# A change to a kernel

A Trainium2 kernel in raw Bass. Each change is traced through the code before it is run; then its result is given, and at the end why.

## The inputs

From the reference program:

~~~python
kernel_name = 'mk_adj_preln_d4_adj_64_ae8ba7'
~~~

The reference program's inputs, by name, type and shape:

~~~text
x: float32 [8192, 64]
adj: float32 [8192, 8192]
L0_gnn_W: float32 [2, 128, 64]
L1_gnn_t: float32 [1]
L2_gnn_W0: float32 [64, 64]
L2_gnn_b0: float32 [64]
L2_gnn_W1: float32 [64, 64]
L2_gnn_b1: float32 [64]
L2_gnn_W2: float32 [64, 64]
L2_gnn_b2: float32 [64]
L3_gnn_W: float32 [64, 64]
~~~

## The kernel

This version passes the check below. Parts that the changes do not touch are left out, as marked.

~~~python
from contextlib import ExitStack
import concourse.bass as bass
from concourse import mybir
F32 = mybir.dt.float32
I32 = mybir.dt.int32
ALU = mybir.AluOpType
ACT = mybir.ActivationFunctionType
AX = mybir.AxisListType.X
P = 128
D = 64
SW = 1024
NT = SW // P
NQ = 4
BANK = 512
NI = SW // BANK
SWEEPS = 7
EPS = 1e-5
F_CONST, B_CONST, R_CONST = 1.0, 0.1, 0.01
TINY = 1.1754944e-38
RSQRT_GUESS = float(0x5F3759DF)
TURNED = (1, 2)
BY_SQUARE = (4, 5, 6)
RING = 8
SQUARE = 32
def strip_of(k, s, T):
    return s if k in (1, 3, 5) else (T - 1) - s
def first_sweep(T, unit, post, turn):
    def block(kind, s, u, units=range(NQ)):
        for q in units:
            unit(kind, 1, s, u, q)
# ... lines 31 to 59 left out
HELD = (0, 1, 2, 3, 7)
def between(T, k, unit, post, turn):
    def some(d, units):
        for q in units:
            unit("diag", k, d, d, q)
    some(T - 3, (0,))
    post(k, T - 1)
    some(T - 3, (1, 2, 3))
    some(T - 2, (0, 1))
    some(T - 1, range(NQ))
    if k == 1:
        turn(2, 0)
    some(T - 2, (2, 3))
    post(k + 1, 0)
    some(T - 4, range(NQ))
def middle_sweep(T, k, unit, post, turn, degrees):
    for s in range(1, T):
        for u in range(s):
            for q in range(NQ):
                unit("shared", k, s, u, q)
                if s > 1 and u == 0 and q == 0:
                    post(k, s - 1)
                    if k == 2:
                        turn(2, s)
            if u == 0 and s == 1 and k == 2:
                turn(2, 1)
            if u == 0 and 3 <= s < T - 1:
                for q in range(NQ):
                    unit("diag", k, s - 3, s - 3, q)
        if k == 3 and s == 1:
            degrees()
def last_sweeps(T, unit, post):
    def block(kind, s, u, units=range(NQ)):
        for q in units:
            unit(kind, 6, s, u, q)
    block("shared", 1, 0)
    for s in range(2, T):
        block("shared", s, 0, (0,))
        post(6, s - 1)
        block("shared", s, 0, (1, 2, 3))
        for n in range(1, s):
            block("shared", s, n)
            if n == s - 1:
                block("diag", s - 2, s - 2)
            if s < T - 1 or n < s - 2:
                block("lower", n - 1, s - 1)
    block("lower", T - 4, T - 2, (0,))
    post(6, T - 1)
    block("lower", T - 4, T - 2, (1, 2, 3))
    block("lower", T - 3, T - 2)
    block("diag", T - 2, T - 2, (0, 1))
    block("lower", 0, T - 1)
# ... lines 112 to 118 left out
def graph_layers(nc, x, adj, wpairs, bias, eye, same, out):
    NTILES = x.shape[1]
    T = NTILES // NT
    assert adj.shape[0] == T * T * NQ and T == 8
    def strip(k, s):
        return strip_of(k, s, T)
    def nothing(*_):
        pass
    units = []
# ... lines 128 to 135 left out
    unit_no = {key: n for n, key in enumerate(units)}
    assert len(unit_no) == len(units)
    def done(key):
        return unit_no[key] + 1
    def block_done(kind, k, s, u):
        return done((kind, k, s, u, NQ - 1))
    def is_kept(key):
        return key[0] == "own" and key[2] in HELD
    loads = [key for key in units if not (key[0] == "diag" and key[1] == 1 and key[2] in HELD)]
    ring_loads = [key for key in loads if not is_kept(key)]
    ring_no = {key: n for n, key in enumerate(ring_loads)}
    kept_no = {key: n for n, key in enumerate(key for key in loads if is_kept(key))}
    def is_summed(key):
        kind, k, s, u, q = key
        return (k == 1 and (kind == "own" or kind == "shared" or (kind == "alone" and s > 0))
                or (kind, k, s) == ("shared", 2, T - 1))
    def is_squared(key):
        kind, k = key[:2]
        return (kind == "shared" and 3 <= k <= 6) or (kind == "diag" and k + 1 in BY_SQUARE)
    def only_squared(key):
        return is_squared(key) and not (key[0] == "shared" and key[1] in (3, 6))
    square_no = {key: n for n, key in enumerate(key for key in units if is_squared(key))}
    squares = list(square_no)
    eye_no = {key: n for n, key in enumerate(
        key for key in units if key[0] == "diag" and key[1] == 6)}
    folds = [key[:4] for key in units if key[4] == NQ - 1 and key[0] in ("diag", "lower")]
    fold_no = {key: n for n, key in enumerate(folds)}
    opened = [key[:4] for key in units if key[4] == 0 and key[0] in ("diag", "lower")]
    bank_of = {}
    for n, key in enumerate(opened):
        kind, k, s, u = key
# ... lines 167 to 173 left out
    for key in opened:
        before_in_bank[key] = in_bank.get(bank_of[key])
        in_bank[bank_of[key]] = key
    def kept_before(k, s):
        return (T - 1) * (k - 1) + s
    def strips_before(k, s):
        return T * (k - 1) + s
    def turns_before(k, s):
        return (T - 1) - s if k == 1 else T + s
    with ExitStack() as ctx:
        def sb(name, shape, dt=F32):
            return ctx.enter_context(nc.sbuf_tensor(name, shape, dt))
        def ps(name, shape):
            return ctx.enter_context(nc.psum_tensor(name, shape, F32))
        def sem(name):
            return ctx.enter_context(nc.semaphore(name))
        ring = sb("ring", [P, RING, 2, SW])
        extra = sb("extra", [P, NQ, 2, SW])
        vecs = sb("vecs", [P, NTILES, 2, D])
        resid = sb("resid", [P, NTILES, D])
        partial = sb("partial", [P, 2, T, BANK])
        row_sums = sb("row_sums", [P, 2, SW])
        row_fold = sb("row_fold", [P, SW])
        scratch = sb("scratch", [P, 3, BANK])
        sum_sb = sb("sum_sb", [P, BANK])
# ... lines 199 to 202 left out
        degree = sb("degree", [P, NTILES])
# ... lines 204 to 206 left out
        x_shift = dinv
# ... lines 208 to 212 left out
        weights = sb("weights", [P, SWEEPS + 2, P])
        bias_sb = sb("bias_sb", [P, 3, D])
        ident = sb("ident", [P, P])
# ... lines 216 to 218 left out
        turn_ps = ps("turn_ps", [P, BANK])
        post_ps = ps("post_ps", [P, BANK])
        banks = [sum_ps[0][:, :], sum_ps[1][:, :], shared_ps[0][:, 0, :], shared_ps[0][:, 1, :]]
        NW = 4
        x_loaded = [sem("x_loaded_first"), sem("x_loaded_second"), sem("x_loaded_rest")]
        w_loaded = sem("w_loaded")
        ring_landed = [sem(f"ring_landed{c}") for c in range(RING)]
        extra_landed = [sem(f"extra_landed{q}") for q in range(NQ)]
        unit_done = sem("unit_done")
        squared = sem("squared")
        eye_added = sem("eye_added")
        vec_ready = sem("vec_ready")
# ... lines 231 to 235 left out
        rows_added = sem("rows_added")
        rows_folded = sem("rows_folded")
# ... lines 238 to 240 left out
        deg_copied = sem("deg_copied")
# ... lines 242 to 246 left out
        turn_copied = sem("turn_copied")
# ... lines 248 to 251 left out
        out_stored = sem("out_stored")
        def after(eng, sem, count):
            if count > 0:
                eng.wait_ge(sem, count)
        def slot_of(key):
            kind, k, s, u, q = key
            if kind == "diag" and k == 1 and s in HELD:
                key = ("own", 1, s, s, q)
            if is_kept(key):
                return extra[:, q], extra_landed[q], 16 * (kept_no[key] // NQ + 1)
            n = ring_no[key]
            return ring[:, n % RING], ring_landed[n % RING], 16 * (n // RING + 1)
        def square_slot(key):
            return extra[:, square_no[key] % NQ]
        rows_at = {}
        rows_of = [[] for _ in range(T + 1)]
        for key in units:
# ... lines 269 to 277 left out
        block = ctx.enter_context(nc.Block())
        @block.sync
        def _(sp):
            first = slice((T - 1) * NT, T * NT)
            sp.dma_start(resid[:, first, :], x[:, first, :]).then_inc(x_loaded[0], 16)
            def wait_for_slot(last):
                if is_kept(last):
                    sp.wait_ge(unit_done, done(("diag", 1, last[2], last[2], last[4])))
                elif only_squared(last):
                    sp.wait_ge(squared, square_no[last] + 1)
                else:
                    sp.wait_ge(unit_done, done(last))
                if last in rows_at:
                    sp.wait_ge(rows_added, rows_at[last])
            for key in loads:
                kind, k, s, u, q = key
                row, col = (s, u) if k == 1 else (strip(k, s), strip(k, u))
                slot, landed, _ = slot_of(key)
                if is_kept(key):
                    if kept_no[key] >= NQ:
                        wait_for_slot(list(kept_no)[kept_no[key] - NQ])
                elif ring_no[key] >= RING:
                    wait_for_slot(ring_loads[ring_no[key] - RING])
                sp.dma_start(slot.rearrange("p b i -> p (b i)"),
                             adj[(row * T + col) * NQ + q]).then_inc(landed, 16)
        @block.gpsimd
        def _(pool):
            pool.wait_ge(w_loaded, 16 * NW)
            for key in eye_no:
                q = key[4]
                slot, landed, count = slot_of(key)
                pool.wait_ge(landed, count)
                for b in range(2):
                    cols = slice((2 * q + b) * P, (2 * q + b + 1) * P)
                    nc.gpsimd.tensor_tensor(slot[:, b, cols], slot[:, b, cols], ident[:, :],
                                            ALU.add).then_inc(eye_added, 1)
        @block.scalar
        def _(act):
            for n, (lo, hi) in enumerate(((T - 2, T - 1), (0, T - 2))):
                act.dma_start(resid[:, lo * NT:hi * NT, :], x[:, lo * NT:hi * NT, :]).then_inc(
                    x_loaded[n + 1], 16)
            def load_constants():
                act.dma_start(ident[:, :], eye).then_inc(w_loaded, 16)
                act.dma_start(weights[:, :, :], wpairs).then_inc(w_loaded, 16)
                act.dma_start(same_row[:, :], same).then_inc(w_loaded, 16)
                act.dma_start(bias_sb[:, :, :], bias).then_inc(w_loaded, 16)
            def by_tile(n, func, done_sem, to, **how):
                for t in range((T - 1 - n) * NT, (T - n) * NT):
                    col = {name: v[:, t:t + 1] for name, v in how.items()}
                    last = nc.scalar.activation(to(t), resid[:, t, :], func, **col)
                last.then_inc(done_sem, 1)
            def add_up(n):
                if n < 3:
                    act.wait_ge(x_loaded[n], 16)
                by_tile(n, ACT.Copy, x_summed, lambda t: unused[:, t, :], accum_out=x_sum)
            def copy_turned(k, s):
                to = partial[:, 0, s, :] if k == 1 else turned_sb[:, :]
                act.wait_ge(turned, turns_before(k, s) + 1)
                if k == 2:
                    after(act, post_done, strips_before(k, s))
                nc.scalar.activation(to, turn_ps[:, :], ACT.Copy).then_inc(turn_copied, 1)
            add_up(1)
            for n in range(1, T):
                if n + 1 < T:
                    add_up(n + 1)
                act.wait_ge(mean_ready, n)
                by_tile(n, ACT.Square, x_squared, lambda t: unused_2[t], bias=neg_mean, accum_out=x_dev)
                act.wait_ge(scale_ready, n)
                by_tile(n, ACT.Relu, vec_ready, lambda t: vecs[:, t, 0, :], bias=x_shift,
                        scale=x_scale)
                if n == 1:
                    load_constants()
                else:
                    copy_turned(1, T + 1 - n)
            def keep(s):
                act.wait_ge(unit_done, block_done("shared", 1, s, s - 1))
                nc.scalar.activation(partial[:, 1, s, :], shared_ps[s % 2][:, 1, :],
                                     ACT.Copy).then_inc(partial_kept, 1)
            def take_sum(s):
                act.wait_ge(unit_done, block_done("own", 1, s, s))
                after(act, post_done, s)
                nc.scalar.activation(sum_sb[:, :], shared_ps[s % 2][:, 0, :],
                                     ACT.Copy).then_inc(sum_copied, 1)
            def post(k, s):
                i = strip(k, s)
                z = post_ps[:, :].rearrange("p (t d) -> p t d", d=D)
                act.wait_ge(post_done, strips_before(k, s) + 1)
                if k == 2:
                    after(act, resid_kept, s)
                for h in range(2):
                    half = slice(h * NT // 2, (h + 1) * NT // 2)
                    tiles = slice(i * NT + half.start, i * NT + half.stop)
                    if k == 1:
                        nc.scalar.activation(vecs[:, tiles, 1, :], z[:, half], ACT.Tanh).then_inc(
                            vec_ready if h else vec_begun, 1)
                    else:
                        nc.scalar.activation(new_x[:, half, :], z[:, half], ACT.Tanh).then_inc(
                            tanh_ready, 1)
            copy_turned(1, 1)
# ... lines 377 to 383 left out
                copy_turned(2, s)
                post(2, s)
            for key in squares:
                m = square_no[key]
                slot, landed, count = slot_of(key)
                act.wait_ge(landed, count)
                act.wait_ge(unit_done, done(squares[m - NQ]) if m >= NQ else
                            block_done("diag", 1, T - 1, T - 1))
                nc.scalar.activation(square_slot(key), slot, ACT.Square).then_inc(squared, 1)
            for s in range(T):
                tiles = slice(strip(7, s) * NT, (strip(7, s) + 1) * NT)
                act.wait_ge(vec_ready, strips_before(SWEEPS + 1, s) + 1)
                act.dma_start(out[:, tiles, :], resid[:, tiles, :]).then_inc(out_stored, 16)
            act.wait_ge(out_stored, 16 * T)
        @block.tensor
        def _(pe):
            waited = {}
            def upto(sem, count):
                if count > waited.get(sem.name, 0):
                    waited[sem.name] = count
                    pe.wait_ge(sem, count)
            def vectors_of(k, col, q):
                if k == 1:
                    upto(vec_ready, T - col)
                    return
                p = [strip(k - 1, s) for s in range(T)].index(col)
                if q < NQ // 2:
                    upto(vec_begun, strips_before(k - 1, p) + 1)
                else:
                    upto(vec_ready, strips_before(k, p) + 1)
            def shared(k, s, u, q):
                key = ("shared", k, s, u, q)
                col = strip(k, u)
                to = shared_ps[s % 2]
                opens, closes = (u, q) == (0, 0), (u, q) == (s - 1, NQ - 1)
                slot, landed, count = slot_of(key)
                if opens and s > 2:
                    upto(partial_kept, kept_before(k, s - 2))
                elif opens and k > 1:
                    upto(partial_kept, kept_before(k - 1, T - 2 if s == 2 else T - 1))
                    upto(folded, fold_no["diag", k - 1, T - 1, T - 1] + 1)
                if opens and k == 1:
                    upto(sum_copied, s - 1)
                elif opens and (k, s) == (2, 1):
                    upto(sum_copied, T)
                vectors_of(k, col, q)
                vectors_of(k + 1, col, q)
                if only_squared(key):
                    upto(squared, square_no[key] + 1)
                else:
                    pe.wait_ge(landed, count)
                    if is_squared(key):
                        upto(squared, square_no[key] + 1)
                direct = square_slot(key) if only_squared(key) else slot
                srcs = ((direct, square_slot(key)) if k == 3 else
                        (square_slot(key), slot) if k == 6 else (direct, direct))
                for b in range(2):
                    for g in range(2):
                        first = opens and b == 0 and not (g == 0 and k == 1 and s == 1)
                        for i in range(NI):
                            last = nc.tensor.matmul(
                                to[i * D:(i + 1) * D, g, :],
                                vecs[:, col * NT + 2 * q + b, (k - 1 + g) % 2, :],
                                srcs[g][:, b, i * BANK:(i + 1) * BANK], start=first,
                                stop=closes and b == 1 and not (g == 0 and k == 1),
                                skip_group_check=True)
                last.then_inc(unit_done, 1)
            def single(key, k, bank, col, opens, closes):
                q = key[4]
                slot, landed, count = slot_of(key)
                vectors_of(k, col, q)
                if only_squared(key):
                    upto(squared, square_no[key] + 1)
                    slot = square_slot(key)
                elif key in eye_no:
                    upto(eye_added, 2 * eye_no[key] + 2)
                elif not (key[0] == "diag" and key[1] == 1 and key[2] in HELD):
                    pe.wait_ge(landed, count)
                for b in range(2):
                    for i in range(NI):
                        last = nc.tensor.matmul(
                            bank[i * D:(i + 1) * D, :], vecs[:, col * NT + 2 * q + b, (k - 1) % 2, :],
                            slot[:, b, i * BANK:(i + 1) * BANK], start=opens and b == 0,
                            stop=closes and b == 1, skip_group_check=True)
                last.then_inc(unit_done, 1)
            at = [0]
            def unit(kind, k, s, u, q):
                key = (kind, k, s, u, q)
                assert unit_no[key] == at[0]
                at[0] += 1
                if kind == "shared":
                    shared(k, s, u, q)
                elif kind in ("alone", "own"):
                    opens = s < 2 and (u, q) == (T - 1, 0)
                    single(key, 1, shared_ps[s % 2][:, 0, :], u, opens,
                           kind == "own" and q == NQ - 1)
                else:
                    if q == 0:
                        before = before_in_bank[key[:4]]
                        if before is not None:
                            upto(folded, fold_no[before] + 1)
                        if bank_of[key[:4]] >= 2:
                            upto(partial_kept, kept_before(k, T - 2))
                            if k == 1:
                                upto(sum_copied, T - 1)
                    single(key, k + 1, banks[bank_of[key[:4]]], strip(k, u), q == 0, q == NQ - 1)
            def turn(k, s):
                i = strip(k, s)
                n = turns_before(k, s)
                if n == 0:
                    pe.wait_ge(w_loaded, 16 * NW)
                vectors_of(k, i, 0)
                vectors_of(k, i, NQ - 1)
                upto(turn_copied, n)
                for t in range(NT // 2):
                    for c in range(2):
                        last = nc.tensor.matmul(
                            turn_ps[c * D:(c + 1) * D, t * P:(t + 1) * P],
                            vecs[:, i * NT + c * NT // 2 + t, (k - 1) % 2, :], ident[:, :],
                            start=True, stop=True)
                last.then_inc(turned, 1)
            def degrees():
                pe.wait_ge(rows_parted, T + 2)
                upto(turn_copied, 2 * T)
                nc.tensor.matmul(turn_ps[:, 0:T * SW // SQUARE], same_row[:, :],
                                 row_parts[:, 0:T, :].rearrange("p s c -> p (s c)"),
                                 start=True, stop=True).then_inc(deg_done, 1)
            def post(k, s):
                i = strip(k, s)
                src = sum_sb[:, :]
                if k == 1:
                    upto(sum_copied, s + 1)
                elif k == 7 or s == 0:
                    src = partial[:, (k - 1) % 2, i, :]
                    upto(folded, 1 + max(fold_no[key] for key in folds
                                         if key[1] == k - 1 and strip(k - 1, key[2]) == i))
                else:
                    upto(sum_ready, kept_before(k, s) - (T - 1))
                if k in TURNED:
                    upto(turn_copied, turns_before(k, s) + 1)
                upto(vec_ready, T + strips_before(k, s))
                terms = [(src, weights[:, k - 1, :])]
                if k in TURNED:
                    turned_rows = partial[:, 0, s, :] if k == 1 else turned_sb[:, :]
                    terms.append((turned_rows, weights[:, SWEEPS + k - 1, :]))
                to = post_ps[:, :].rearrange("p (c t d) -> p t c d", c=2, d=D)
                for t in range(NT // 2):
                    for n, (rows, w) in enumerate(terms):
                        last = nc.tensor.matmul(to[:, t], rows[:, t * P:(t + 1) * P], w,
                                                start=n == 0, stop=n == len(terms) - 1,
                                                skip_group_check=True)
                last.then_inc(post_done, 1)
            first_sweep(T, unit, post, turn)
            between(T, 1, unit, post, turn)
# ... lines 538 to 542 left out
        def _(dve):
            n_steps = [0]
            def then(ins):
                n_steps[0] += 1
                ins.then_inc(step, 1)
                dve.wait_ge(step, n_steps[0])
# ... lines 549 to 564 left out
            def norm(src, dst, half, dones, scale=None):
                total, mean, var, t, y = (small[:, c, half] for c in range(5))
                c1, c2 = cen[:, half, :], cen2[:, half, :]
                n = half.stop - half.start
                then(nc.vector.reduce_sum(total, src, AX))
                then(nc.vector.tensor_scalar(mean, total, 1.0 / D, None, ALU.mult))
                then(nc.vector.tensor_tensor(c1, src, spread(mean, n), ALU.subtract))
                then(nc.vector.tensor_tensor(c2, c1, c1, ALU.mult))
                then(nc.vector.reduce_sum(total, c2, AX))
                then(nc.vector.tensor_scalar(var, total, 1.0 / D, EPS, ALU.mult, ALU.add))
                rsqrt(y, var, t)
                if scale is not None:
                    then(nc.vector.tensor_tensor(y, y, scale, ALU.mult))
                for part, to, done_sem in ends(dst, half, dones):
                    y = small[:, 4, part]
                    nc.vector.scalar_tensor_tensor(
                        out=to, in0=cen[:, part, :], scalar=0.0, in1=spread(y, n // len(dones)),
                        op0=ALU.max, op1=ALU.mult).then_inc(done_sem, 1)
            KEPT = {2: 0, 3: T, 6: 2 * T}
            def post(k, s):
                i = strip(k, s)
                strip_tiles = slice(i * NT, (i + 1) * NT)
                x_strip = resid[:, strip_tiles, :]
                z = post_ps[:, :].rearrange("p (t d) -> p t d", d=D)
                if k != 2:
                    dve.wait_ge(post_done, strips_before(k, s) + 1)
                dve.wait_ge(vec_ready, strips_before(k + 1, s))
                if k in KEPT:
                    after(dve, resid_kept, KEPT[k] + s)
                if k == 7:
                    if s == 0:
                        dve.wait_ge(resid_kept, 3 * T)
                    then(nc.vector.tensor_tensor(cen[:, :, :], z, spread(dinv[:, strip_tiles]),
                                                 ALU.mult))
                    nc.vector.tensor_tensor(x_strip, x_strip, cen[:, :, :],
                                            ALU.add).then_inc(vec_ready, 1)
                elif s == T - 1:
                    update(k, s, slice(0, NT), z, (vec_begun, vec_ready))
                else:
                    update(k, s, slice(0, NT // 2), z, (vec_begun,))
                    update(k, s, slice(NT // 2, NT), z, (vec_ready,))
                if k in KEPT:
                    nc.vector.tensor_copy(x_strip, new_x[:, :, :]).then_inc(resid_kept, 1)
            def update(k, s, half, z, dones):
                n = half.stop - half.start
                first = strip(k, s) * NT
                tiles = slice(first + half.start, first + half.stop)
                x_i, h_i = resid[:, tiles, :], vecs[:, tiles, 0, :]
                m = n // len(dones)
                v_next = [vecs[:, first + half.start + c * m:first + half.start + (c + 1) * m,
                               k % 2, :] for c in range(len(dones))]
                new, c1, c2 = new_x[:, half, :], cen[:, half, :], cen2[:, half, :]
                z_all, z = z, z[:, half]
                if k == 2:
                    dve.wait_ge(tanh_ready, 2 * s + half.stop // (NT // 2))
                    then(nc.vector.tensor_tensor(new, new, x_i, ALU.add))
                    norm(new, v_next, half, dones)
# ... lines 622 to 641 left out
            def fold(kind, k, s, u):
# ... lines 643 to 648 left out
                if (kind, s) == ("diag", 0):
                    nc.vector.tensor_copy(to, bank).then_inc(folded, 1)
                    return
                dve.wait_ge(partial_kept, kept_before(k, s))
                nc.vector.tensor_tensor(to, bank, to, ALU.add).then_inc(folded, 1)
            def take_sum(k, s):
                i = strip(k, s)
                dve.wait_ge(unit_done, block_done("shared", k, s, s - 1))
                dve.wait_ge(post_done, strips_before(k, s))
                dve.wait_ge(folded, fold_no["diag", k - 1, T - 1 - s, T - 1 - s] + 1)
                nc.vector.tensor_tensor(sum_sb[:, :], shared_ps[s % 2][:, 0, :],
                                        partial[:, (k - 1) % 2, i, :], ALU.add).then_inc(sum_ready, 1)
            def keep(k, s):
                nc.vector.tensor_copy(partial[:, k % 2, strip(k, s), :],
                                      shared_ps[s % 2][:, 1, :]).then_inc(partial_kept, 1)
            def add_rows(key):
                of_strip = rows_of[key[2] if key[1] == 1 else T]
# ... lines 666 to 678 left out
            def fold_rows(s):
# ... lines 680 to 689 left out
                if s == T:
                    dve.wait_ge(rows_parted, T + 1)
                    nc.vector.tensor_tensor(row_parts[:, 0, :], row_parts[:, 0, :],
                                            row_parts[:, T, :], ALU.add).then_inc(rows_parted, 1)
            def copy_degrees():
                dve.wait_ge(deg_done, 1)
                squares_of = turn_ps[:, 0:T * SW // SQUARE].rearrange("p (t a) -> p t a", a=P // SQUARE)
                for a in range(P // SQUARE):
                    rows = slice(a * SQUARE, (a + 1) * SQUARE)
                    nc.vector.tensor_copy(degree[rows, :], squares_of[rows, :, a]).then_inc(
                        deg_copied, 1)
            def inverse_roots():
                deg, floor, y, t = (dtmp[:, c, :] for c in range(4))
                dve.wait_ge(deg_copied, P // SQUARE)
                then(nc.vector.tensor_scalar(deg, degree[:, :], 1.0, None, ALU.add))
                then(nc.vector.tensor_scalar(floor, deg, TINY, None, ALU.max))
                rsqrt(y, floor, t)
                then(nc.vector.scalar_tensor_tensor(out=dinv[:, :], in0=deg, scalar=0.0, in1=y,
                                                    op0=ALU.is_gt, op1=ALU.mult))
            def first_norm():
                tiles = slice((T - 1) * NT, T * NT)
                dve.wait_ge(x_loaded[0], 16)
                norm(resid[:, tiles, :], [vecs[:, tiles, 0, :]], slice(0, NT), (vec_ready,))
            def mean(n):
                tiles = slice((T - 1 - n) * NT, (T - n) * NT)
                dve.wait_ge(x_summed, n)
                nc.vector.tensor_scalar(neg_mean[:, tiles], x_sum[:, tiles], -1.0 / D, None,
                                        ALU.mult).then_inc(mean_ready, 1)
# ... lines 718 to 795 left out
def kernel(x, adj, L0_gnn_W, L1_gnn_t, L2_gnn_W0, L2_gnn_b0, L2_gnn_W1, L2_gnn_b1, L2_gnn_W2,
# ... lines 797 to 801 left out
    n = x.shape[0]
    t = n // SW
    a = {}
    a["x_rows"] = np.ascontiguousarray(np.asarray(x).reshape(n // P, P, D).transpose(1, 0, 2))
    a["adj_units"] = np.ascontiguousarray(
        np.asarray(adj).reshape(t, SW, t, NQ, 2, P).transpose(0, 2, 3, 5, 4, 1)).reshape(
            t * t * NQ, P, 2 * SW)
    w0 = np.asarray(L0_gnn_W)
    eye = np.eye(P, dtype=np.float32)
# ... lines 811 to 817 left out
        np.stack([np.asarray(b) for b in (L2_gnn_b0, L2_gnn_b1, L2_gnn_b2)]), (P, 3, D)))
    a["eye"] = eye
    a["same_rows"] = np.tile(eye[:SQUARE, :SQUARE], (P // SQUARE, P // SQUARE))
    nc = bacc.Bacc("TRN2", target_bir_lowering=False, num_devices=1)
    aps = [nc.dram_tensor(name, v.shape, mb.dt.float32, kind="ExternalInput").ap()
           for name, v in a.items()]
    out = nc.dram_tensor("out_rows", a["x_rows"].shape, mb.dt.float32, kind="ExternalOutput").ap()
    graph_layers(nc, *aps, out)
    r = run_bass_kernel_spmd(nc, [a], core_ids=[0])
    rows = r.results[0]["out_rows"]
    return np.ascontiguousarray(rows.transpose(1, 0, 2)).reshape(n, D)
~~~

## The check

Each version is built for the chip and then run in the instruction-level simulator with its race detector on. The run must end, and the outputs must be finite and agree with the reference within bounds. A version can fail by a data race, a semaphore race, a deadlock, NaN or inf, wrong values, a read of memory that it has not written, or a refusal by the build. The simulator fills memory that was never written with NaN and refuses most reads of bytes that still belong to an earlier tile.

## Change 1, to the kernel above

~~~diff
--- before.py
+++ after.py
@@ -20,7 +20,8 @@
 RSQRT_GUESS = float(0x5F3759DF)
 TURNED = (1, 2)
 BY_SQUARE = (4, 5, 6)
-RING = 8
+SLOTS = 13
+TWICE = (3, 6)
 SQUARE = 32
 def strip_of(k, s, T):
     return s if k in (1, 3, 5) else (T - 1) - s
@@ -63,6 +64,8 @@
         for q in units:
             unit("diag", k, d, d, q)
     some(T - 3, (0,))
+    if k in TWICE:
+        unit("again", k, T - 1, T - 2, NQ - 1)
     post(k, T - 1)
     some(T - 3, (1, 2, 3))
     some(T - 2, (0, 1))
@@ -72,11 +75,22 @@
     some(T - 2, (2, 3))
     post(k + 1, 0)
     some(T - 4, range(NQ))
+def twice(unit, k, s, u, q):
+    unit("shared", k, s, u, q)
+    if q > 0:
+        unit("again", k, s, u, q - 1)
+    elif u > 0:
+        unit("again", k, s, u - 1, NQ - 1)
+    elif s > 1:
+        unit("again", k, s - 1, s - 2, NQ - 1)
 def middle_sweep(T, k, unit, post, turn, degrees):
     for s in range(1, T):
         for u in range(s):
             for q in range(NQ):
-                unit("shared", k, s, u, q)
+                if k in TWICE:
+                    twice(unit, k, s, u, q)
+                else:
+                    unit("shared", k, s, u, q)
                 if s > 1 and u == 0 and q == 0:
                     post(k, s - 1)
                     if k == 2:
@@ -91,12 +105,15 @@
 def last_sweeps(T, unit, post):
     def block(kind, s, u, units=range(NQ)):
         for q in units:
-            unit(kind, 6, s, u, q)
+            if kind == "shared":
+                twice(unit, 6, s, u, q)
+            else:
+                unit(kind, 6, s, u, q)
     block("shared", 1, 0)
     for s in range(2, T):
-        block("shared", s, 0, (0,))
+        block("shared", s, 0, (0, 1))
         post(6, s - 1)
-        block("shared", s, 0, (1, 2, 3))
+        block("shared", s, 0, (2, 3))
         for n in range(1, s):
             block("shared", s, n)
             if n == s - 1:
@@ -104,8 +121,10 @@
             if s < T - 1 or n < s - 2:
                 block("lower", n - 1, s - 1)
     block("lower", T - 4, T - 2, (0,))
+    unit("again", 6, T - 1, T - 2, NQ - 1)
+    block("lower", T - 4, T - 2, (1,))
     post(6, T - 1)
-    block("lower", T - 4, T - 2, (1, 2, 3))
+    block("lower", T - 4, T - 2, (2, 3))
     block("lower", T - 3, T - 2)
     block("diag", T - 2, T - 2, (0, 1))
     block("lower", 0, T - 1)
@@ -139,25 +158,36 @@
         return unit_no[key] + 1
     def block_done(kind, k, s, u):
         return done((kind, k, s, u, NQ - 1))
-    def is_kept(key):
-        return key[0] == "own" and key[2] in HELD
-    loads = [key for key in units if not (key[0] == "diag" and key[1] == 1 and key[2] in HELD)]
-    ring_loads = [key for key in loads if not is_kept(key)]
-    ring_no = {key: n for n, key in enumerate(ring_loads)}
-    kept_no = {key: n for n, key in enumerate(key for key in loads if is_kept(key))}
     def is_summed(key):
         kind, k, s, u, q = key
         return (k == 1 and (kind == "own" or kind == "shared" or (kind == "alone" and s > 0))
                 or (kind, k, s) == ("shared", 2, T - 1))
     def is_squared(key):
         kind, k = key[:2]
-        return (kind == "shared" and 3 <= k <= 6) or (kind == "diag" and k + 1 in BY_SQUARE)
-    def only_squared(key):
-        return is_squared(key) and not (key[0] == "shared" and key[1] in (3, 6))
-    square_no = {key: n for n, key in enumerate(key for key in units if is_squared(key))}
-    squares = list(square_no)
+        return kind == "again" or (kind, k) in (("shared", 4), ("shared", 5)) or (
+            kind == "diag" and k + 1 in BY_SQUARE)
+    squares = [key for key in units if is_squared(key)]
+    square_no = {key: n for n, key in enumerate(squares)}
     eye_no = {key: n for n, key in enumerate(
         key for key in units if key[0] == "diag" and key[1] == 6)}
+    def load_of(key):
+        kind, k, s, u, q = key
+        if kind == "again":
+            return ("shared", k, s, u, q)
+        if kind == "diag" and k == 1 and s in HELD:
+            return ("own", 1, s, s, q)
+        return key
+    loads = [key for key in units if load_of(key) == key]
+    last_use = {load_of(key): key for key in units}
+    ROWS = SLOTS - 1
+    free_at = [-SLOTS + n for n in range(SLOTS - 1)] + [done(("diag", 2, T - 4, T - 4, NQ - 1))]
+    slot_no, landing, had_slot, loads_in = {}, {}, {}, [[] for _ in range(SLOTS)]
+    for key in loads:
+        slot_no[key] = c = free_at.index(min(free_at))
+        free_at[c] = done(last_use[key])
+        had_slot[key] = loads_in[c][-1] if loads_in[c] else None
+        loads_in[c].append(key)
+        landing[key] = 16 * len(loads_in[c])
     folds = [key[:4] for key in units if key[4] == NQ - 1 and key[0] in ("diag", "lower")]
     fold_no = {key: n for n, key in enumerate(folds)}
     opened = [key[:4] for key in units if key[4] == 0 and key[0] in ("diag", "lower")]
@@ -174,6 +204,13 @@
     for key in opened:
         before_in_bank[key] = in_bank.get(bank_of[key])
         in_bank[bank_of[key]] = key
+    def roles(kind, k):
+        if k not in TWICE:
+            return (0, 1)
+        return (0,) if (kind == "shared") == (k == 3) else (1,)
+    def role_done(k, g, s):
+        return max(block_done(kind, k, s, s - 1) for kind in ("shared", "again")
+                   if (kind, k, s, s - 1, 0) in unit_no and g in roles(kind, k))
     def kept_before(k, s):
         return (T - 1) * (k - 1) + s
     def strips_before(k, s):
@@ -187,12 +224,11 @@
             return ctx.enter_context(nc.psum_tensor(name, shape, F32))
         def sem(name):
             return ctx.enter_context(nc.semaphore(name))
-        ring = sb("ring", [P, RING, 2, SW])
-        extra = sb("extra", [P, NQ, 2, SW])
-        vecs = sb("vecs", [P, NTILES, 2, D])
+        slots = sb("slots", [P, SLOTS, 2, SW])
+        vecs = sb("vecs", [P, 2, NTILES, D])
         resid = sb("resid", [P, NTILES, D])
         partial = sb("partial", [P, 2, T, BANK])
-        row_sums = sb("row_sums", [P, 2, SW])
+        row_sums = slots[:, ROWS]
         row_fold = sb("row_fold", [P, SW])
         scratch = sb("scratch", [P, 3, BANK])
         sum_sb = sb("sum_sb", [P, BANK])
@@ -219,11 +255,11 @@
         turn_ps = ps("turn_ps", [P, BANK])
         post_ps = ps("post_ps", [P, BANK])
         banks = [sum_ps[0][:, :], sum_ps[1][:, :], shared_ps[0][:, 0, :], shared_ps[0][:, 1, :]]
-        NW = 4
+        NW = 3
         x_loaded = [sem("x_loaded_first"), sem("x_loaded_second"), sem("x_loaded_rest")]
+        eye_loaded = sem("eye_loaded")
         w_loaded = sem("w_loaded")
-        ring_landed = [sem(f"ring_landed{c}") for c in range(RING)]
-        extra_landed = [sem(f"extra_landed{q}") for q in range(NQ)]
+        slot_landed = [sem(f"slot_landed{c}") for c in range(SLOTS)]
         unit_done = sem("unit_done")
         squared = sem("squared")
         eye_added = sem("eye_added")
@@ -254,15 +290,9 @@
             if count > 0:
                 eng.wait_ge(sem, count)
         def slot_of(key):
-            kind, k, s, u, q = key
-            if kind == "diag" and k == 1 and s in HELD:
-                key = ("own", 1, s, s, q)
-            if is_kept(key):
-                return extra[:, q], extra_landed[q], 16 * (kept_no[key] // NQ + 1)
-            n = ring_no[key]
-            return ring[:, n % RING], ring_landed[n % RING], 16 * (n // RING + 1)
-        def square_slot(key):
-            return extra[:, square_no[key] % NQ]
+            key = load_of(key)
+            c = slot_no[key]
+            return slots[:, c], slot_landed[c], landing[key]
         rows_at = {}
         rows_of = [[] for _ in range(T + 1)]
         for key in units:
@@ -280,35 +310,28 @@
         def _(sp):
             first = slice((T - 1) * NT, T * NT)
             sp.dma_start(resid[:, first, :], x[:, first, :]).then_inc(x_loaded[0], 16)
-            def wait_for_slot(last):
-                if is_kept(last):
-                    sp.wait_ge(unit_done, done(("diag", 1, last[2], last[2], last[4])))
-                elif only_squared(last):
-                    sp.wait_ge(squared, square_no[last] + 1)
-                else:
-                    sp.wait_ge(unit_done, done(last))
-                if last in rows_at:
-                    sp.wait_ge(rows_added, rows_at[last])
             for key in loads:
                 kind, k, s, u, q = key
                 row, col = (s, u) if k == 1 else (strip(k, s), strip(k, u))
                 slot, landed, _ = slot_of(key)
-                if is_kept(key):
-                    if kept_no[key] >= NQ:
-                        wait_for_slot(list(kept_no)[kept_no[key] - NQ])
-                elif ring_no[key] >= RING:
-                    wait_for_slot(ring_loads[ring_no[key] - RING])
+                before = had_slot[key]
+                if before is not None:
+                    sp.wait_ge(unit_done, done(last_use[before]))
+                    if before in rows_at:
+                        sp.wait_ge(rows_added, rows_at[before])
+                elif slot_no[key] == ROWS:
+                    sp.wait_ge(rows_folded, T + 1)
                 sp.dma_start(slot.rearrange("p b i -> p (b i)"),
                              adj[(row * T + col) * NQ + q]).then_inc(landed, 16)
         @block.gpsimd
         def _(pool):
-            pool.wait_ge(w_loaded, 16 * NW)
+            pool.wait_ge(eye_loaded, 16)
             for key in eye_no:
                 q = key[4]
                 slot, landed, count = slot_of(key)
                 pool.wait_ge(landed, count)
                 for b in range(2):
-                    cols = slice((2 * q + b) * P, (2 * q + b + 1) * P)
+                    cols = slice(b * BANK + q * P, b * BANK + (q + 1) * P)
                     nc.gpsimd.tensor_tensor(slot[:, b, cols], slot[:, b, cols], ident[:, :],
                                             ALU.add).then_inc(eye_added, 1)
         @block.scalar
@@ -316,8 +339,8 @@
             for n, (lo, hi) in enumerate(((T - 2, T - 1), (0, T - 2))):
                 act.dma_start(resid[:, lo * NT:hi * NT, :], x[:, lo * NT:hi * NT, :]).then_inc(
                     x_loaded[n + 1], 16)
+            act.dma_start(ident[:, :], eye).then_inc(eye_loaded, 16)
             def load_constants():
-                act.dma_start(ident[:, :], eye).then_inc(w_loaded, 16)
                 act.dma_start(weights[:, :, :], wpairs).then_inc(w_loaded, 16)
                 act.dma_start(same_row[:, :], same).then_inc(w_loaded, 16)
                 act.dma_start(bias_sb[:, :, :], bias).then_inc(w_loaded, 16)
@@ -343,7 +366,7 @@
                 act.wait_ge(mean_ready, n)
                 by_tile(n, ACT.Square, x_squared, lambda t: unused_2[t], bias=neg_mean, accum_out=x_dev)
                 act.wait_ge(scale_ready, n)
-                by_tile(n, ACT.Relu, vec_ready, lambda t: vecs[:, t, 0, :], bias=x_shift,
+                by_tile(n, ACT.Relu, vec_ready, lambda t: vecs[:, 0, t, :], bias=x_shift,
                         scale=x_scale)
                 if n == 1:
                     load_constants()
@@ -368,7 +391,7 @@
                     half = slice(h * NT // 2, (h + 1) * NT // 2)
                     tiles = slice(i * NT + half.start, i * NT + half.stop)
                     if k == 1:
-                        nc.scalar.activation(vecs[:, tiles, 1, :], z[:, half], ACT.Tanh).then_inc(
+                        nc.scalar.activation(vecs[:, 1, tiles, :], z[:, half], ACT.Tanh).then_inc(
                             vec_ready if h else vec_begun, 1)
                     else:
                         nc.scalar.activation(new_x[:, half, :], z[:, half], ACT.Tanh).then_inc(
@@ -384,12 +407,12 @@
                 copy_turned(2, s)
                 post(2, s)
             for key in squares:
-                m = square_no[key]
                 slot, landed, count = slot_of(key)
-                act.wait_ge(landed, count)
-                act.wait_ge(unit_done, done(squares[m - NQ]) if m >= NQ else
-                            block_done("diag", 1, T - 1, T - 1))
-                nc.scalar.activation(square_slot(key), slot, ACT.Square).then_inc(squared, 1)
+                if key[0] == "again":
+                    act.wait_ge(unit_done, done(load_of(key)))
+                else:
+                    act.wait_ge(landed, count)
+                nc.scalar.activation(slot, slot, ACT.Square).then_inc(squared, 1)
             for s in range(T):
                 tiles = slice(strip(7, s) * NT, (strip(7, s) + 1) * NT)
                 act.wait_ge(vec_ready, strips_before(SWEEPS + 1, s) + 1)
@@ -411,8 +434,8 @@
                     upto(vec_begun, strips_before(k - 1, p) + 1)
                 else:
                     upto(vec_ready, strips_before(k, p) + 1)
-            def shared(k, s, u, q):
-                key = ("shared", k, s, u, q)
+            def shared(kind, k, s, u, q):
+                key = (kind, k, s, u, q)
                 col = strip(k, u)
                 to = shared_ps[s % 2]
                 opens, closes = (u, q) == (0, 0), (u, q) == (s - 1, NQ - 1)
@@ -426,25 +449,20 @@
                     upto(sum_copied, s - 1)
                 elif opens and (k, s) == (2, 1):
                     upto(sum_copied, T)
-                vectors_of(k, col, q)
-                vectors_of(k + 1, col, q)
-                if only_squared(key):
+                for g in roles(kind, k):
+                    vectors_of(k + g, col, q)
+                if is_squared(key):
                     upto(squared, square_no[key] + 1)
                 else:
                     pe.wait_ge(landed, count)
-                    if is_squared(key):
-                        upto(squared, square_no[key] + 1)
-                direct = square_slot(key) if only_squared(key) else slot
-                srcs = ((direct, square_slot(key)) if k == 3 else
-                        (square_slot(key), slot) if k == 6 else (direct, direct))
                 for b in range(2):
-                    for g in range(2):
+                    for g in roles(kind, k):
                         first = opens and b == 0 and not (g == 0 and k == 1 and s == 1)
                         for i in range(NI):
                             last = nc.tensor.matmul(
                                 to[i * D:(i + 1) * D, g, :],
-                                vecs[:, col * NT + 2 * q + b, (k - 1 + g) % 2, :],
-                                srcs[g][:, b, i * BANK:(i + 1) * BANK], start=first,
+                                vecs[:, (k - 1 + g) % 2, col * NT + 2 * q + b, :],
+                                slot[:, b, i * BANK:(i + 1) * BANK], start=first,
                                 stop=closes and b == 1 and not (g == 0 and k == 1),
                                 skip_group_check=True)
                 last.then_inc(unit_done, 1)
@@ -452,17 +470,16 @@
                 q = key[4]
                 slot, landed, count = slot_of(key)
                 vectors_of(k, col, q)
-                if only_squared(key):
+                if is_squared(key):
                     upto(squared, square_no[key] + 1)
-                    slot = square_slot(key)
                 elif key in eye_no:
                     upto(eye_added, 2 * eye_no[key] + 2)
-                elif not (key[0] == "diag" and key[1] == 1 and key[2] in HELD):
+                elif load_of(key) == key:
                     pe.wait_ge(landed, count)
                 for b in range(2):
                     for i in range(NI):
                         last = nc.tensor.matmul(
-                            bank[i * D:(i + 1) * D, :], vecs[:, col * NT + 2 * q + b, (k - 1) % 2, :],
+                            bank[i * D:(i + 1) * D, :], vecs[:, (k - 1) % 2, col * NT + 2 * q + b, :],
                             slot[:, b, i * BANK:(i + 1) * BANK], start=opens and b == 0,
                             stop=closes and b == 1, skip_group_check=True)
                 last.then_inc(unit_done, 1)
@@ -471,8 +488,8 @@
                 key = (kind, k, s, u, q)
                 assert unit_no[key] == at[0]
                 at[0] += 1
-                if kind == "shared":
-                    shared(k, s, u, q)
+                if kind in ("shared", "again"):
+                    shared(kind, k, s, u, q)
                 elif kind in ("alone", "own"):
                     opens = s < 2 and (u, q) == (T - 1, 0)
                     single(key, 1, shared_ps[s % 2][:, 0, :], u, opens,
@@ -491,16 +508,14 @@
                 i = strip(k, s)
                 n = turns_before(k, s)
                 if n == 0:
-                    pe.wait_ge(w_loaded, 16 * NW)
+                    pe.wait_ge(eye_loaded, 16)
                 vectors_of(k, i, 0)
                 vectors_of(k, i, NQ - 1)
                 upto(turn_copied, n)
                 for t in range(NT // 2):
-                    for c in range(2):
-                        last = nc.tensor.matmul(
-                            turn_ps[c * D:(c + 1) * D, t * P:(t + 1) * P],
-                            vecs[:, i * NT + c * NT // 2 + t, (k - 1) % 2, :], ident[:, :],
-                            start=True, stop=True)
+                    pair = vecs[:, (k - 1) % 2, i * NT + 2 * t:i * NT + 2 * t + 2, :]
+                    last = nc.tensor.transpose(turn_ps[:, t * P:(t + 1) * P],
+                                               pair.rearrange("p c d -> p (c d)"), ident[:, :])
                 last.then_inc(turned, 1)
             def degrees():
                 pe.wait_ge(rows_parted, T + 2)
@@ -512,6 +527,7 @@
                 i = strip(k, s)
                 src = sum_sb[:, :]
                 if k == 1:
+                    upto(w_loaded, 16 * NW)
                     upto(sum_copied, s + 1)
                 elif k == 7 or s == 0:
                     src = partial[:, (k - 1) % 2, i, :]
@@ -526,8 +542,11 @@
                 if k in TURNED:
                     turned_rows = partial[:, 0, s, :] if k == 1 else turned_sb[:, :]
                     terms.append((turned_rows, weights[:, SWEEPS + k - 1, :]))
-                to = post_ps[:, :].rearrange("p (c t d) -> p t c d", c=2, d=D)
+                to = post_ps[:, :].rearrange("p (t i) -> p t i", i=P)
                 for t in range(NT // 2):
+                    if k == 3:
+                        last = nc.tensor.transpose(to[:, t], src[:, t * P:(t + 1) * P], ident[:, :])
+                        continue
                     for n, (rows, w) in enumerate(terms):
                         last = nc.tensor.matmul(to[:, t], rows[:, t * P:(t + 1) * P], w,
                                                 start=n == 0, stop=n == len(terms) - 1,
@@ -609,10 +628,9 @@
                 n = half.stop - half.start
                 first = strip(k, s) * NT
                 tiles = slice(first + half.start, first + half.stop)
-                x_i, h_i = resid[:, tiles, :], vecs[:, tiles, 0, :]
+                x_i, h_i = resid[:, tiles, :], vecs[:, 0, tiles, :]
                 m = n // len(dones)
-                v_next = [vecs[:, first + half.start + c * m:first + half.start + (c + 1) * m,
-                               k % 2, :] for c in range(len(dones))]
+                v_next = [vecs[:, k % 2, first + half.start + c * m:first + half.start + (c + 1) * m, :] for c in range(len(dones))]
                 new, c1, c2 = new_x[:, half, :], cen[:, half, :], cen2[:, half, :]
                 z_all, z = z, z[:, half]
                 if k == 2:
@@ -653,12 +671,13 @@
                 nc.vector.tensor_tensor(to, bank, to, ALU.add).then_inc(folded, 1)
             def take_sum(k, s):
                 i = strip(k, s)
-                dve.wait_ge(unit_done, block_done("shared", k, s, s - 1))
+                dve.wait_ge(unit_done, role_done(k, 0, s))
                 dve.wait_ge(post_done, strips_before(k, s))
                 dve.wait_ge(folded, fold_no["diag", k - 1, T - 1 - s, T - 1 - s] + 1)
                 nc.vector.tensor_tensor(sum_sb[:, :], shared_ps[s % 2][:, 0, :],
                                         partial[:, (k - 1) % 2, i, :], ALU.add).then_inc(sum_ready, 1)
             def keep(k, s):
+                dve.wait_ge(unit_done, role_done(k, 1, s))
                 nc.vector.tensor_copy(partial[:, k % 2, strip(k, s), :],
                                       shared_ps[s % 2][:, 1, :]).then_inc(partial_kept, 1)
             def add_rows(key):
@@ -693,14 +712,17 @@
                                             row_parts[:, T, :], ALU.add).then_inc(rows_parted, 1)
             def copy_degrees():
                 dve.wait_ge(deg_done, 1)
-                squares_of = turn_ps[:, 0:T * SW // SQUARE].rearrange("p (t a) -> p t a", a=P // SQUARE)
+                squares_of = turn_ps[:, 0:T * SW // SQUARE].rearrange(
+                    "p (s c t a) -> p s c t a", s=T, c=2, a=P // SQUARE)
+                to = degree[:, :].rearrange("p (s t c) -> p s c t", s=T, c=2)
                 for a in range(P // SQUARE):
                     rows = slice(a * SQUARE, (a + 1) * SQUARE)
-                    nc.vector.tensor_copy(degree[rows, :], squares_of[rows, :, a]).then_inc(
-                        deg_copied, 1)
+                    for c in range(2):
+                        nc.vector.tensor_copy(to[rows, :, c], squares_of[rows, :, c, :, a]).then_inc(
+                            deg_copied, 1)
             def inverse_roots():
                 deg, floor, y, t = (dtmp[:, c, :] for c in range(4))
-                dve.wait_ge(deg_copied, P // SQUARE)
+                dve.wait_ge(deg_copied, 2 * P // SQUARE)
                 then(nc.vector.tensor_scalar(deg, degree[:, :], 1.0, None, ALU.add))
                 then(nc.vector.tensor_scalar(floor, deg, TINY, None, ALU.max))
                 rsqrt(y, floor, t)
@@ -709,7 +731,7 @@
             def first_norm():
                 tiles = slice((T - 1) * NT, T * NT)
                 dve.wait_ge(x_loaded[0], 16)
-                norm(resid[:, tiles, :], [vecs[:, tiles, 0, :]], slice(0, NT), (vec_ready,))
+                norm(resid[:, tiles, :], [vecs[:, 0, tiles, :]], slice(0, NT), (vec_ready,))
             def mean(n):
                 tiles = slice((T - 1 - n) * NT, (T - n) * NT)
                 dve.wait_ge(x_summed, n)
@@ -802,9 +824,10 @@
     n = x.shape[0]
     t = n // SW
     a = {}
-    a["x_rows"] = np.ascontiguousarray(np.asarray(x).reshape(n // P, P, D).transpose(1, 0, 2))
+    a["x_rows"] = np.ascontiguousarray(
+        np.asarray(x).reshape(t, 2, NQ, P, D).transpose(3, 0, 2, 1, 4)).reshape(P, n // P, D)
     a["adj_units"] = np.ascontiguousarray(
-        np.asarray(adj).reshape(t, SW, t, NQ, 2, P).transpose(0, 2, 3, 5, 4, 1)).reshape(
+        np.asarray(adj).reshape(t, SW, t, 2, NQ, P).transpose(0, 2, 4, 5, 3, 1)).reshape(
             t * t * NQ, P, 2 * SW)
     w0 = np.asarray(L0_gnn_W)
     eye = np.eye(P, dtype=np.float32)
@@ -825,4 +848,5 @@
     graph_layers(nc, *aps, out)
     r = run_bass_kernel_spmd(nc, [a], core_ids=[0])
     rows = r.results[0]["out_rows"]
-    return np.ascontiguousarray(rows.transpose(1, 0, 2)).reshape(n, D)
+    return np.ascontiguousarray(
+        rows.reshape(P, t, NQ, 2, D).transpose(1, 3, 2, 0, 4)).reshape(n, D)
~~~

### Trace

1. Hunks in order.
- `RING` gives way to `SLOTS = 13` and `TWICE = (3, 6)`.
- `between`, `middle_sweep`, `last_sweeps` gain "again" units; `twice` is new; `post(6, ...)` moves one unit pair later.
- Load bookkeeping: `load_of`, `last_use`, `free_at`, `slot_no`, `had_slot`, `landing`; `roles` and `role_done`.
- SBUF: `slots` replaces `ring`, `extra` and `row_sums`; `vecs` becomes `[P, 2, NTILES, D]`.
- Semaphores: `NW = 3`, `eye_loaded`, 13 `slot_landed`.
- SP slot waits rewritten; Pool waits `eye_loaded` and uses new diagonal columns; ACT squares in place.
- PE: `shared(kind, ...)` by roles; `turn` and `post(3, .)` use `transpose`; new column order in `post`.
- DVE: `role_done` waits in `take_sum` and `keep`; `copy_degrees` reordered, `deg_copied` to 8.
- Host: `x_rows`, `adj_units` and the result are permuted.

2. Space. Before: 8 + 4 slots of 8 KiB plus `row_sums` 8 KiB, 104 KiB per partition. After: 13 × 8 = 104 KiB. No growth; `vecs` keeps its bytes. Semaphores go up by two (12 landed become 13, plus `eye_loaded`).

3. Node order. `adj_units` transposed by (0, 2, 4, 5, 3, 1) gives slot[p, b, i] = adj[row·1024 + i, col·1024 + b·512 + q·128 + p]. `x_rows` puts node b·512 + q·128 + p in tile 2q + b. The matmul pairs `slot[:, b, ...]` with tile `2 * q + b`, so they agree. The diagonal has i = b·512 + q·128 + p, which is `b * BANK + q * P`. The inverse `rows.reshape(P, t, NQ, 2, D).transpose(1, 3, 2, 0, 4)` restores (t, half, q, p, d). Closed.

4. `turn`. The pair of tiles 2t, 2t+1 is contiguous in the new `vecs`, a [128, 128] operand; its transpose puts feature d of half c on partition c·64 + d, column t·128 + p. That is the layout of the accumulated rows. In `post`, column t·128 + c·64 + d of `post_ps` is tile 2t + c, so `z` as `(t d)` agrees. The Trainium skill's TensorE page puts a PE transpose's output in PSUM, with data and identity from SBUF; all here are fp32, each output 128 columns inside one bank.

5. `post(3, .)` drops `weights[:, 2, :]` for the identity. Is that slab an identity? Its contents are in the left-out host lines 811-817, and `L1_gnn_t` is among the arguments. The printed signature names W for the first layer and W0, W1, W2 for the three squared sweeps, with none evident for sweep 3. Not settled by printed lines.

6. Degrees. Column s·32 + i//32 of `turn_ps`; i//128 = 4c + t and a = (i//32) % 4, matching `(s c t a)`. The destination `(s t c)` is tile 8s + 2t + c. Four values of a times two of c give 8 increments; `2 * P // SQUARE` = 8. Closed.

7. Constants. `eye_loaded` is incremented by one DMA; Pool waits 16, and PE waits 16 at turn(1, 7), where n = 7 − 7 = 0. The other three give 48 = `16 * NW`, waited in post with k = 1, ahead of `degrees` reading `same_row`. `post(3, .)` follows turn(1, 7) on PE. Closed.

8. Slots. The first twelve loads take slots 0 to 11 without waiting. A later load waits `done(last_use[before])` and, where summed, `rows_added`. For a held "own" block, `last_use` is its "diag" unit; for a doubled block, the "again" unit. Thus reuse follows every PE reader. ACT squares and Pool additions precede the PE read through `squared` or `eye_added`, so `unit_done` covers them too. Each landing semaphore has one outstanding load. Closed.

9. Slot 12 is also `row_sums`. Its initial value is the end of diag(2, 4, 4, 3), the last unit of `between(2)`. That diagonal's own load ties but sits at a lower index, and `index(min)` takes the lower. Twelve sweep-3 loads use the others, four for s = 1 and eight for s = 2; shared(3, 3, 0, 0) takes slot 12. SP waits `rows_folded` T + 1 = 9. `fold_rows` covers s = 0 to T, nine calls; its reads and increment are partly left out. PE's `degrees` after s = 1 does not need that load.

10. In-place squares, first trip: shared(3,1,0,0), then shared(3,1,0,1), then again(3,1,0,0). ACT waits `done(load_of(key))`, squares the same slot, increments `squared`; PE waits `square_no + 1`. The raw read is complete before the write. Middle: again(3,2,1,3) follows shared(3,3,0,0). Last: again(3,7,6,3) follows diag(3,5,5,0); its load is long landed. ACT follows unit order, and every item needs a load or an earlier unit, so PE and ACT form no cycle.

11. Roles. At k = 3 the "shared" unit has role 0 (raw) and "again" role 1 (squared). At k = 6, "shared" has role 1 (raw) and "again" role 0 (squared). These equal the old `srcs`. The roles write separate 2 KiB banks, so each group's `start` clears its own; the skill's PSUM page makes the zero region one bank by quadrant.

12. PSUM reuse. again(6,4,0,0) opens shared_ps[0][:, 0]; sum 2 must have been read. PE passed post(6,2), which waited `sum_ready`, earlier. For role 1, `partial_kept` s − 2 is waited at opening. At s = 1, `kept_before(k - 1, T - 1)` covers the strip-7 banks and post(5,7) covers its sum. DVE `keep(3,s)` now waits the "again" end; `take_sum` waits role 0. Reading bank 0 while PE writes bank 1 is allowed.

13. Vectors. post(6, .) overwrites sweep-5 vectors, while "again" at k = 6 reads sweep 6. post(5,0) overwrites sweep 4 first, in `between(4)`, after again(3,7,6,3) in `between(3)`. No late reader is overtaken.

14. Could DVE's new waits lock with PE? take_sum(6,3) waits again(6,3,2,3), which follows diag(1,1), lower(1,2) and shared(6,4,0,0). Those blocks need earlier folds in their banks; with alternating banks these are lower(0,1) and lower(0,2), both before the end of shared(6,3,2,3). keep(3,1) waits a unit after `degrees`, which needs `rows_parted` 10 from fold_rows(T). A cycle needs DVE to issue fold_rows(T) after keep(3,1). The DVE order and bank choice are in left-out lines; the rows concern sweep 2 and can be folded earlier. No printed line makes the cycle.

15. Weighing. No printed line gives a race, a bad operand or a wrong index. The residual risks are the sweep-3 weight (F) and the DVE order around `degrees` (D). The riskiest new access is the ACT square over a slot that PE read raw, closed by `act.wait_ge(unit_done, done(load_of(key)))` and PE's wait on `squared`. The forecast is a pass.

Verdict before the run: it passes the check (chance of passing: 77 in 100).

### Result

The version passed the check. It also gave the right result on a Trainium2 chip.

## Why change 1 passed

A near version failed with a data race:

~~~text
RaceCondition: Single-core race (core 0)
READ(weights) without proper synchronization with prior op WRITE(weights) that updates w_loaded to 16, but this READ only waited on w_loaded >= 0. The prior op is SDMA packets on HWDGE queue of Activation (qActDynamicHW) engines 0,1,2,3,4,5,6,7,8,9,10,11,12,13,14,15 (#3 on engine 0).
Prior Instruction I-2637 : ACT DMACopy out=[dt.float32@weights_set:[[1152, 128], [1, 1152]]] in=[dt.float32@w_pairs_set:[[1152, 128], [1, 1152]]] queue=qActDynamicHW mode=Copy oob_is_err=True cce_op=AluOpType.bypass single_packet=False ant_dge_precooked=True  update:S[w_loaded]+=16
[cut]
~~~

From that version to this one:

~~~diff
--- before.py
+++ after.py
@@ -528,4 +528,5 @@
                 src = sum_sb[:, :]
                 if k == 1:
+                    upto(w_loaded, 16 * NW)
                     upto(sum_copied, s + 1)
                 elif k == 7 or s == 0:
~~~

It could most easily have broken where the constants' wait was split. Before, `turn` at n = 0 ran `pe.wait_ge(w_loaded, 16 * NW)` with `NW = 4`, so every later PE read of `ident`, `weights` and `same_row` was covered. The change gives `ident` its own `eye_loaded`, and `turn` and Pool now wait only on that. `weights` is still loaded by `load_constants` on `w_loaded`, and its first PE reader is `post` with k = 1.

The added `upto(w_loaded, 16 * NW)` in that branch waits for 48, three DMAs of 16. Later posts and `degrees` follow on PE's queue.

The near version lacks exactly this line. Its message names the pair: a READ of `weights` that "only waited on w_loaded >= 0", against the ACT DMA I-2637 that raises `w_loaded` to 16. The reader is likely the post matmul that takes `weights[:, k - 1, :]`; the message does not print its instruction.

The rule, from the DMA skill page, is that data has landed only at the full increment. The message enforces it: no other wait ordered the pair. The wait is for 48 because three DMAs share one semaphore: the total of all three guarantees each has landed, whereas 16 could mix their increments.

The trace in hindsight. The forecast was right. Step 7 decided it: it counted 48 and placed the wait in post with k = 1, ahead of `degrees`. Step 15 ranked the in-place ACT square as riskiest, whereas the near run broke on the constants that step 7 closes. Step 5 left open the dropped `weights` term for k = 3, as host lines are left out; the pass settles that the values agree. Step 14 assumed alternating banks and left the DVE order open; the pass shows no deadlock, in the simulator and in the chip run. Steps 9 and 14 rest partly on left-out lines of `fold_rows`.

To carry over. When one load is moved off a shared completion semaphore onto its own, list every reader of the loads left behind and find, for each, a wait for their full count that comes before its first read.
